# A change to a kernel

A Trainium2 kernel in raw Bass. Each change is traced through the code before it is run; then its result is given, and at the end why.

## The inputs

From the reference program:

~~~python
kernel_name = 'mk_xattn_seq_d2_seqx_r8_13e8ea'
~~~

The reference program's inputs, by name, type and shape:

~~~text
x: float32 [4, 256, 256]
ctx_2048: float32 [4, 512, 256]
mask_Bx1xSxS2_ff0: float32 [4, 1, 256, 512]
mask_BxS2_bf1: bool [4, 512]
L0_xattn_Wq: float32 [256, 256]
L0_xattn_bq: float32 [256]
L0_xattn_Wk: float32 [256, 64]
L0_xattn_bk: float32 [64]
L0_xattn_Wv: float32 [256, 64]
L0_xattn_bv: float32 [64]
L0_xattn_Wo: float32 [256, 256]
L0_xattn_bo: float32 [256]
L0_xattn_gamma: float32 [256]
L0_xattn_beta: float32 [256]
L1_xattn_ln1_w: float32 [256]
L1_xattn_ln1_b: float32 [256]
L1_xattn_q_w: float32 [256, 256]
L1_xattn_q_b: float32 [256]
L1_xattn_k_w: float32 [256, 256]
L1_xattn_k_b: float32 [256]
L1_xattn_v_w: float32 [256, 256]
L1_xattn_v_b: float32 [256]
L1_xattn_cproj_w: float32 [256, 256]
L1_xattn_cproj_b: float32 [256]
L1_xattn_ln2_w: float32 [256]
L1_xattn_ln2_b: float32 [256]
L1_xattn_fc_w: float32 [256, 1024]
L1_xattn_fc_b: float32 [1024]
L1_xattn_proj_w: float32 [1024, 256]
L1_xattn_proj_b: float32 [256]
~~~

## The kernel

This version passes the check below. Parts that the changes do not touch are left out, as marked.

~~~python
from contextlib import ExitStack
import numpy as np
import concourse.bass as bass
from concourse import mybir
ALU = mybir.AluOpType
ACT = mybir.ActivationFunctionType
AX = mybir.AxisListType
F32 = mybir.dt.float32
BF16 = mybir.dt.bfloat16
I32 = mybir.dt.int32
U8 = mybir.dt.uint8
B, LQ, LK, D = 4, 256, 512, 256
P = 128
QT, KT, C = LQ // P, LK // P, D // P
INNER = 4 * D
FT = INNER // P
HD = (8, 16)
NH = (32, 16)
NG = (8, 16)
KF = tuple(g * d for g, d in zip(NG, HD))
UH = 8
NU = tuple(h // UH for h in NH)
STEPS = 4
BANKS = 4
SR, TR = 3, 2
LAG = 8
PR = 3
VW = 32
Q_PART = (0, 0, 0, 1, 1, 2)
K_PART = (0, 1, 2, 0, 1, 0)
PAIRS = len(Q_PART)
PROD = tuple(PAIRS * d for d in HD)
M_ROW = 96
MASK_ROW = M_ROW + 3
HALVES, HALF = 2, 64
UG = NG[0] // HALVES
GH = NH[0] // NG[0]
H_ROWS = PROD[0]
HM_ROWS = PROD[0] + 3
BANK_ORDER = ((0, 2, 1, 3), (0, 1, 2, 3))
CS = 4
WIDE = UH * (LK + LQ)
SCALE = tuple(float(d) ** -0.5 for d in HD)
FAR = float(2.0 ** 127)
EPS = (1e-6, 1e-5, 1e-5)
GELU_CUBE = 0.044715
GELU_SCALE = 8.0 * GELU_CUBE * float(np.sqrt(2.0 / np.pi))
UNITS = [(0, b, u) for b in range(B) for u in range(NU[0])] + [(1, b, u) for b in range(B) for u in range(NU[1])]
L1_FIRST = B * NU[0]
BATCH_STEPS = NU[0] * STEPS
ALL = len(UNITS) * STEPS
LB = LAG * BANKS
SLOTS = ALL * BANKS
UNIT_SLOTS = STEPS * BANKS
BATCH_SLOTS = BATCH_STEPS * BANKS
L1_SLOT = L1_FIRST * UNIT_SLOTS
PV_AT = 1
BURST_AT, BURST = 3, 2
WARM = 18
SPACING = 6
EV_AT = 2
EVACUATE = [(STEPS * n + STEPS - 1 + LAG + 1) * BANKS + EV_AT for n in range(len(UNITS))]
LAST_PV = EVACUATE[-1]
NORM_AT = 3
AFFINE = 6
FULL_AT = 2
GELU_AT = (2, 3)
K1_AT = (4, BATCH_SLOTS + 8, 3 * BATCH_SLOTS - 40, 3 * BATCH_SLOTS)
DUE = {"k0": (0, 8, 76, 130), "q0": (0, 18, 88, 138), "v": (0, 44, 140, 200), "k1": (12, 96, 230, 250), "c0": (100,)}
MAX_AT = 7
FILL, GROUP = 4, 3
XR_AT = 8
WRITE_AT = 6
PARTS = {"k0": 4, "q0": 4, "v": 2, "k1": 4, "q1": 4, "c0": 4, "a": 1, "y": 1, "w": 4, "f": 4, "p": 8, "m": 1, "o": 1, "flag": 1}
def affine_at(t):
    t += NORM_AT
    return t if 1 <= t % UNIT_SLOTS <= 9 else UNIT_SLOTS * -(-t // UNIT_SLOTS) + 1
def centre_at(t):
    return affine_at(t) + AFFINE + 4
def parts_of(n):
    return PARTS[n] if n in PARTS else PARTS[n[:2]] if n[:2] in PARTS else PARTS[n[0]]
def schedule():
    used, pieces, order = {}, {}, []
    small = [(UNIT_SLOTS * (n + 1) + MAX_AT, "m", n) for n in range(len(UNITS))]
    small += [(EVACUATE[n] + 3, "o", n) for n in range(len(UNITS))]
    small.sort()
    large = [(n, b) for b in range(B) for n in ("k0", "q0", "v0", "v1", "v2", "v3", "k1_0", "k1_1")]
    for b in range(B):
        large += [(n, b) for n in ("a0", "w0", "y1", "q1", "a1", "w1", "y2", "f0", "f1", "f2", "f3", "p0", "p1")]
    large.append(("c0", 0))
    first = [(n, 0) for n in ("k0", "q0", "v0", "v1", "v2", "v3", "flag")]
    for op in first:
        order.append(op)
        pieces.setdefault(-1, []).extend((*op, a) for a in range(parts_of(op[0])))
        used[op] = -1
    large = [op for op in large if op not in first]
    def ready(n, b):
        last = {0: (b + 1) * NU[0] - 1, 1: L1_FIRST + (b + 1) * NU[1] - 1}
        after = {"k0": lambda: [(("k1_1", b - 2), 10)] if b > 1 else [],
                 "q0": lambda: [(("k0", b), 0), (("q0", b - 1), 12)], "v": lambda: [(("k0", b), 0)], "k1": lambda: [(("k0", b), 0)],
                 "a0": lambda: [(("o", last[0]), 2)] + ([(("q1", b - 1), 0)] if b else []), "w0": lambda: [(("a0", b), 1)],
                 "y1": lambda: [(("w0", b), centre_at(used["w0", b]) - used["w0", b] + 2)] if ("w0", b) in used else [(("w0", b), 0)], "q1": lambda: [(("y1", b), 1)],
                 "a1": lambda: [(("o", last[1]), 2), (("f3", b - 1) if b else ("q1", B - 1), 0)], "w1": lambda: [(("a1", b), 1)],
                 "y2": lambda: [(("w1", b), NORM_AT + 3)], "f": lambda: [(("y2", b), 1)] + ([(("p1", b - 1), 0)] if b else []) + [((f"f{i}", b), GELU_AT[1] if i + 2 == int(n[1]) else 0) for i in range(int(n[1]))],
                 "p": lambda: [(("f3", b), 1 if b == B - 1 else GELU_AT[1] + 2)] + [((f"p{i}", b), 0) for i in range(int(n[1]))], "c0": lambda: []}
        key = n if n in after else n[:2] if n[:2] in after else n[0]
        w = BATCH_SLOTS * (b - 1)
        second = 16 * (n == "k1_1")
        at = {"k0": w + (8 if b == 1 else -6), "q0": w, "v": w + 10, "k1": K1_AT[b] + second, "c0": 40}.get(key, 0)
        for op, d in after[key]():
            if op not in used:
                return None
            at = max(at, used[op] + d)
        return at
    def due(n, b):
        key = n if n in ("k0", "q0", "c0") else n[:2] if n[:2] == "k1" else n[0]
        if key in DUE:
            return DUE[key][b] + (16 * (n == "k1_1") if key == "k1" else 8 * int(n[1]) if key == "v" else 0)
        return (ready(n, b) or 0) + (2 if n[0] in "awy" else 16)
# ... lines 120 to 122 left out
    def next_bank(busy):
        if busy is not None:
            return 1 - bank_of[busy]
        return last_bank if bank_free[last_bank] < bank_free[1 - last_bank] else 1 - last_bank
    def start(op, busy):
        nonlocal last_bank
        bank = next_bank(busy)
        bank_of[op], last_bank = bank, bank
        order.append(op)
    def finish(op, k):
        used[op] = k + 1 + (done == k)
        bank_free[bank_of[op]] = used[op] + 2 + (FULL_AT + 1 if op[0][:2] in ("k0", "q0", "k1", "q1") else 2 if op[0] == "o" else 0)
# ... lines 135 to 174 left out
    for op in order:
        place[op] = (bank_of[op], seq[bank_of[op]])
        seq[bank_of[op]] += 1
    rank = {op: i for i, op in enumerate(order)}
    ops = sorted(((k, *op) for op, k in used.items()), key=lambda o: (o[0], rank[o[1], o[2]]))
    return ops, place, pieces, end
OPS, PLACE, PIECES, END = schedule()
AT = {(n, b): t for t, n, b in OPS}
SPLITS = [(AT[n, b], n, b) for _, n, b in OPS if n in ("k0", "q0", "k1_0", "k1_1", "q1")]
SPLIT = {(n, b): i for i, (_, n, b) in enumerate(SPLITS)}
def split_at(i):
    at = SPLITS[i][0]
    return at if at < 0 else at + FULL_AT + 1 if at % UNIT_SLOTS <= 5 else UNIT_SLOTS * -(-at // UNIT_SLOTS)
def outside(t, first, last):
    while first <= t % UNIT_SLOTS <= last:
        t += 1
    return t
def write_at(i):
    t = max(split_at(i) + WRITE_AT + 4 * (i > 0 and split_at(i) == split_at(i - 1)), SPLITS[i][0])
    return t if t < LB else outside(t, 4, MAX_AT + 1)
def reads():
    first = {}
# ... lines 197 to 199 left out
        _, b, u = UNITS[n]
        c = n - L1_FIRST
        used = n - CS + 1 if c >= CS else (B - 2 + c - 1) * NU[0] if c >= 2 else 0
        made = max(write_at(SPLIT[key, b]) for key in ("q1", f"k1_{u}"))
        first[1, n] = max(used * UNIT_SLOTS + LB if used else 0, made + 8 + 2 * u)
    at, taken = {}, set()
# ... lines 206 to 210 left out
        at[key] = t
    return at
def halves(i):
    return C if SPLITS[i][1][0] == "q" else 1
READS = reads()
def ops_at(t, names=None):
    return [(n, b) for s, n, b in OPS if s == t and (names is None or n in names)]
COL = {}
# ... lines 219 to 221 left out
NCOL = sum(w for _, w in COL.values())
ROW = {n: i for i, n in enumerate(("bo", "gamma", "beta", "cb", "pb"))}
def build(nc, xT, x, ctxT, mask, keymask, keymaskT, Wq0, Wk0, Wv, Wo0, Wq1, Wk1, Wc1, fcw, pjw, cols, rows, eye, out):
    with ExitStack() as ctx:
        def sb(name, shape, dt=F32):
            return ctx.enter_context(nc.sbuf_tensor(name, shape, dt))
        def sem(name):
            return ctx.enter_context(nc.semaphore(name))
# ... lines 230 to 232 left out
        wo0 = sb("wo0", [P, C, D])
        wq1 = sb("wq1", [P, C, D])
        wk1 = sb("wk1", [P, C, D])
        wc1 = sb("wc1", [P, C, D])
# ... lines 237 to 245 left out
        c0 = sb("c0", [P, 2, D])
# ... lines 247 to 273 left out
        fT = sb("fT", [P, C, LQ])
# ... lines 275 to 277 left out
        res = sb("res", [P, B, QT, D])
# ... lines 279 to 289 left out
        sc = [ctx.enter_context(nc.psum_tensor(f"sc{i}", [P, LK], F32)) for i in range(SR)]
        stb = [ctx.enter_context(nc.psum_tensor(f"st{i}", [P, LK], F32)) for i in range(TR)]
        outp = ctx.enter_context(nc.psum_tensor("outp", [P, LK], F32))
        misc = [ctx.enter_context(nc.psum_tensor(f"misc{i}", [P, LK], F32)) for i in range(2)]
        D_ROWS = (H_ROWS, MASK_ROW + 1)
        kd = tuple(nc.dram_tensor(f"kd{l}", [B, D_ROWS[l], NG[l], LK], BF16).ap() for l in range(2))
        qd = tuple(nc.dram_tensor(f"qd{l}", [B, D_ROWS[l], NH[l], LQ], BF16).ap() for l in range(2))
        def keys0(b):
            return stack0[:, b % 2, 0:UG * LK].rearrange("p (u k) -> p u k", u=UG)
        def queries0(b):
            return stack0[:, b % 2, UG * LK:WIDE].rearrange("p (h q) -> p h q", q=LQ)
        def slot1(n):
            return (n - L1_FIRST) % CS
        def queries1(n):
            s = slot1(n)
            if s < 2:
                return qs1[:, s]
            return stack0[:, s - 2, UH * LK:WIDE].rearrange("p (h t) -> p h t", h=UH)
        def keys1(n):
            s = slot1(n)
            if s < 2:
                return ks1[:, s]
            return stack0[:, s - 2, 0:UH * LK].rearrange("p (h t) -> p h t", h=UH)
        def half_rows(half, rows):
            return slice(half * HALF, half * HALF + rows)
        def score_place(k):
            layer = UNITS[k // (2 * UH)][0]
            c = k % (2 * UH)
            half = 1 - c % HALVES if layer == 0 else 0
            h, t = divmod(c // HALVES, QT) if layer == 0 else divmod(c, QT)
            return half, h, t
        W_COUNT = (3, 1, 1, 3, 1, 2, 1)
# ... lines 322 to 359 left out
        s_x1r = sem("x1_biased")
        s_h1r = sem("h1_biased")
        s_out = sem("out_written")
        s_hi = sem("first_high_parts_ready")
        s_gu = sem("gelu_cubic_ready")
        s_gt = sem("gelu_tanh_ready")
        s_g = sem("gelu_ready")
        FC = tuple(f"f{i}" for i in range(FT // 2))
        def gelus(n, b):
            return b * len(FC) + int(n[1]) + 1
        def gelu_pair(i):
            return g[:, 2 * i:2 * i + 2, :].rearrange("p k q -> p (k q)")
        def full(eng, n, b):
            bank, i = PLACE[n, b]
            eng.wait_ge(s_mf[bank], i + 1)
            return misc[bank]
        def take(eng, n, b):
            bank, i = PLACE[n, b]
            if i > 0:
                eng.wait_ge(s_me[bank], i)
            return misc[bank]
        def filled(ins, n, b):
            ins.then_inc(s_mf[PLACE[n, b][0]], 1)
        def freed(ins, n, b):
            return ins.then_inc(s_me[PLACE[n, b][0]], 1)
        def emptied(eng, b, *names):
            for n in names:
                bank, i = PLACE[n, b]
                eng.wait_ge(s_me[bank], i + 1)
        class Chain:
            def __init__(self, s):
                self.s, self.k = s, 0
            def link(self, eng, ins):
                ins.then_inc(self.s, 1)
                self.k += 1
                eng.wait_ge(self.s, self.k)
        def await_(eng, s, value):
            if value > 0:
                eng.wait_ge(s, value)
        def write_count(i):
            return sum(16 * PAIRS for k in range(i % PR, i + 1, PR))
        def stack0_count(b):
            return 16 * 2 * HALVES * (b // 2 + 1)
        def max_count(n):
            return sum(16 * HALVES if UNITS[k][0] == 0 else 16 for k in range(n % 2, n + 1, 2))
        MOMENTS = {**{(0, b): AT["w0", b] + 1 for b in range(B)}, **{(1, b): affine_at(AT["w0", b]) + AFFINE for b in range(B)},
                   **{(2, b): AT["w1", b] + 1 for b in range(B)}}
        CENTRE = {**{(0, b): affine_at(AT["w0", b]) for b in range(B)}, **{(1, b): centre_at(AT["w0", b]) for b in range(B)},
                  **{(2, b): AT["w1", b] + NORM_AT for b in range(B)}}
        NORM = {key: k for k, key in enumerate(sorted(MOMENTS, key=lambda key: (MOMENTS[key], key)))}
        def norms_at(table, t):
            return sorted(key for key in table if table[key] == t)
        centred = sorted((CENTRE[i, b], {1: "y1", 2: "y2"}[i], b) for i, b in CENTRE if i > 0)
        ZS = {(n, b): k for k, (_, n, b) in enumerate(centred)}
        FIRST = 2
        def parts_made(eng, i):
            if i < FIRST:
                eng.wait_ge(s_pt0, i + 1)
            else:
                eng.wait_ge(s_pt, i - FIRST + 1)
        def split(eng, chain, i):
            _, name, b = SPLITS[i]
            s, r = i % PR, KF[0] if name == "k0" else P
            emptied(eng, b, name)
            a, p3 = pf[0:r, s, :], parts[0:r, s]
            chain.link(eng, eng.tensor_tensor(a, a, p3[:, 0], ALU.subtract))
            chain.link(eng, eng.tensor_copy(p3[:, 1], a))
            eng.tensor_tensor(p3[:, 2], a, p3[:, 1], ALU.subtract).then_inc(s_pt0 if i < FIRST else s_pt, 1)
# ... lines 428 to 442 left out
        def written(eng, *names):
            for key in names:
                i = SPLIT[key]
                eng.wait_ge(s_wr[i % PR], write_count(i))
        HIGH = tuple(tuple(k for k in range(PAIRS) if part[k] == 0) for part in (K_PART, Q_PART))
        LOW = tuple(tuple(k for k in range(PAIRS) if part[k] != 0) for part in (K_PART, Q_PART))
        def c1(n, c=0, rows=P):
            k = COL[n][0] + c
            return col[0:rows, k:k + 1]
        def rowb(n):
            return row[:, ROW[n]:ROW[n] + 1, :].to_broadcast([P, QT, D])
        block = ctx.enter_context(nc.Block())
        @block.sync
        def _(sp):
            def load_ctx(b):
                sp.dma_start(cxT[:, b % 2], ctxT[b:b + 1].rearrange("o (c p) k -> p (o c) k", p=P)).then_inc(s_ctx[b % 2], 16)
            def load_xT(b):
                sp.dma_start(xTs[:], xT[b:b + 1].rearrange("o (c p) q -> p (o c) q", p=P)).then_inc(s_xT, 16)
            def load_x(b):
                sp.dma_start(xs[:], x[b:b + 1].rearrange("o (t p) d -> p (o t) d", p=P)).then_inc(s_x, 16)
            def write(i):
                parts_made(sp, i)
                write_pairs(sp, i, range(PAIRS))
# ... lines 466 to 493 left out
            def max_rows(n):
                layer, b, u = UNITS[n]
                emptied(sp, n, "m")
                if layer == 1:
                    sp.wait_ge(s_sf, (n + 1) * STEPS * BANKS)
                    sp.dma_start(queries1(n)[M_ROW:M_ROW + 3], mrows[:, n % 2, :]).then_inc(s_mi[n % 2], 16)
                    return
                w = 3 * 2 * UH // HALVES
                for half in range(HALVES):
                    r = half * HALF + H_ROWS
                    sp.dma_start(queries0(b)[r:r + 3, u * GH:(u + 1) * GH, :],
                                 mrows[half * w:(half + 1) * w, n % 2, :]).then_inc(s_mi[n % 2], 16)
            def constant_rows():
                n1 = 3 * NG[1]
                sp.wait_ge(s_dinit, 1)
                sp.wait_ge(s_kmr, 1)
                sp.dma_start(kd[1][:, M_ROW:MASK_ROW].rearrange("b r h t -> (r h) b t"),
                             ones[0:n1].unsqueeze(1).to_broadcast([n1, B, LK])).then_inc(s_rows, 16)
                sp.dma_start(kd[1][:, MASK_ROW:MASK_ROW + 1].rearrange("b r h t -> b (r h) t"),
                             kmrow[:].unsqueeze(1).to_broadcast([B, NG[1], LK])).then_inc(s_rows, 16)
                sp.dma_start(qd[1][:, M_ROW:MASK_ROW].rearrange("b r h t -> (r h) b t"),
                             zeros[0:n1].unsqueeze(1).to_broadcast([n1, B, LQ])).then_inc(s_rows, 16)
                sp.dma_start(qd[1][:, MASK_ROW:MASK_ROW + 1].rearrange("b r h t -> (r h) b t"),
                             ones[0:NH[1], 0:LQ].unsqueeze(1).to_broadcast([NH[1], B, LQ])).then_inc(s_rows, 16)
            def load(i, tile, src):
                sp.dma_start(tile[:], src).then_inc(s_w[i], 16)
# ... lines 520 to 543 left out
            for k in range(END + 1):
# ... lines 545 to 555 left out
                for n, b in ops_at(k - 1) if k > 0 else ():
# ... lines 557 to 565 left out
                    if n[0] == "p":
                        emptied(sp, b, n)
                        t = int(n[1])
                        sp.dma_start(out[b:b + 1, t * P:(t + 1) * P].rearrange("o p d -> (o p) d"), y[:, t, :]).then_inc(s_out, 16)
                if k == (BATCH_STEPS - 2) * BANKS:
                    constant_rows()
                if k == L1_SLOT + LB:
                    sp.wait_ge(s_tf, L1_SLOT)
                    sp.dma_start(wfc, fcw.rearrange("(c p) n -> p c n", p=P)).then_inc(s_w[5], 16)
                    sp.dma_start(wpj, pjw.rearrange("(c p) n -> p c n", p=P)).then_inc(s_w[5], 16)
            sp.wait_ge(s_out, 16 * QT * B)
        @block.gpsimd
        def _(pool):
# ... lines 579 to 591 left out
            def masks():
                pool.wait_ge(s_km, 32)
                setup.link(pool, pool.tensor_scalar(kmcol[:], kmcol8[:], FAR, -FAR, ALU.mult, ALU.add))
                pool.tensor_scalar(kmrow[:], kmrow8[:], FAR, -FAR, ALU.mult,
                                   ALU.add).then_inc(s_kmr, 1)
                pool.wait_ge(s_kmr, 1)
            def biases():
                for l, n in enumerate(("bv0", "bv1")):
                    for c in range(C):
                        last = pool.tensor_copy(bvb[:, l, c, :], c1(n, c).to_broadcast([P, P]))
                last.then_inc(s_const, 1)
            def split_maxima(n):
                layer, s = UNITS[n][0], n % 2
                pool.wait_ge(s_sr, (n + 1) * STEPS * BANKS)
                if n > 1:
                    emptied(pool, n - 2, "m")
                hs = HALVES if layer == 0 else 1
                p3 = mparts[:, s, :].rearrange("p (s i c) -> p i s c", s=hs, i=3)
                m, a = (t[:, s, :].rearrange("p (s c) -> p s c", s=hs) for t in (mx, mres))
                chain.link(pool, pool.tensor_copy(p3[:, 0], m))
                chain.link(pool, pool.tensor_tensor(a, m, p3[:, 0], ALU.subtract))
                chain.link(pool, pool.tensor_copy(p3[:, 1], a))
                pool.tensor_tensor(p3[:, 2], a, p3[:, 1], ALU.subtract).then_inc(s_mp, 1)
            def inv_std(b, i):
                pool.wait_ge(s_mv, NORM[i, b] + 1)
                chain.link(pool, pool.tensor_scalar(ve[:, i, :], mv[:, i, :, 1], EPS[i], None, ALU.add))
                pool.tensor_tensor(rstd[:, i, :], ve[:, i, :], halfm[:], ALU.pow).then_inc(s_rs, 1)
            def add_bias(b):
                emptied(pool, 0, "c0")
                pool.wait_ge(s_x, 16 * (b + 1))
                pool.tensor_tensor(xr[:], xs[:], c0[:, 0:1, :].to_broadcast([P, QT, D]), ALU.add).then_inc(s_xr, 1)
            def clamp(b):
                t = slice(b * QT, (b + 1) * QT)
                pool.tensor_scalar(mk[:, t], mk[:, t], -FAR, FAR, ALU.max, ALU.min).then_inc(s_mkc, 1)
            for i, (at, _, _) in enumerate(SPLITS):
                if at == -1 and i >= FIRST:
# ... lines 628 to 633 left out
            for k in range(END):
                if k % UNIT_SLOTS == 0 and 0 < k <= SLOTS:
                    split_maxima(k // UNIT_SLOTS - 1)
                for b in range(1, B):
                    if k == (b - 1) * BATCH_SLOTS + 2 * UNIT_SLOTS + MAX_AT:
                        clamp(b)
                for n, b in ops_at(k):
                    if n == "w1":
                        emptied(pool, b, "w1")
                        pool.tensor_tensor(res[:, b], h1[:], row[:, ROW["pb"]:ROW["pb"] + 1, :].to_broadcast([P, QT, D]),
                                           ALU.add).then_inc(s_h1r, 1)
                for i, b in norms_at(MOMENTS, k):
                    inv_std(b, i)
                for b in (b for i, b in norms_at(CENTRE, k) if i == 0):
                    pool.wait_ge(s_z0, b + 1)
                    chain.link(pool, pool.tensor_tensor(h0[:], z[:], rowb("gamma"), ALU.mult))
                    pool.tensor_tensor(x1[:], h0[:], rowb("beta"), ALU.add).then_inc(s_x1, 1)
                    pool.wait_ge(s_x1, b + 1)
                    pool.tensor_tensor(res[:, b], x1[:], c0[:, 1:2, :].to_broadcast([P, QT, D]),
                                       ALU.add).then_inc(s_x1r, 1)
                for i, (at, _, _) in enumerate(SPLITS):
                    if at >= 0 and split_at(i) == k:
                        split(pool, chain, i)
                b = k // BATCH_SLOTS - 1
# ... lines 658 to 660 left out
        def _(dve):
# ... lines 662 to 666 left out
            def find_mask():
                dve.wait_ge(s_mask, 16)
                dve.tensor_reduce(mabs[:], mk, AX.XY, ALU.max, apply_absolute_value=True).then_inc(s_fl, 1)
                m = full(dve, "flag", 0)
                freed(dve.tensor_reduce(flag[:], m[0:1, 0:P], AX.X, ALU.max), "flag", 0)
            def biases():
                m = full(dve, "c0", 0)
                for l, n in enumerate(("bo", "cb")):
                    ins = dve.tensor_tensor(c0[:, l, :], m[:, l * D:(l + 1) * D], row[:, ROW[n], :], ALU.add)
                freed(ins, "c0", 0)
            def maxima(k):
                n = k // (2 * UH)
                half, h, t = score_place(k)
                c = half * UH + h * QT + t
                if k % (2 * UH) == 0 and n > 1:
                    dve.wait_ge(s_mp, n - 1)
                dve.wait_ge(s_sf, k + 1)
                dve.tensor_reduce(mx[:, n % 2, c:c + 1], sc[k % SR][:], AX.X, ALU.max,
                                  negate=True).then_inc(s_sr, 1)
# ... lines 686 to 706 left out
            def moments(b, i, src):
                for t in range(QT):
                    ins = dve.bn_stats(st6[:, t, :], src[:, t, :])
                chain.link(dve, ins)
                for t in range(QT):
                    ins = dve.bn_aggr(mv[:, i, t, :], st6[:, t, :])
                ins.then_inc(s_mv, 1)
            def centre(b, i, src):
                dve.wait_ge(s_rs, NORM[i, b] + 1)
                for t in range(QT):
                    ins = dve.tensor_scalar(z[:, t, :], src[:, t, :], mv[:, i, t, 0:1], rstd[:, i, t:t + 1],
                                            ALU.subtract, ALU.mult)
                return ins
            def flat(a):
                return a.rearrange("p t d -> p (t d)")
            for i in range(FIRST):
                split(dve, chain, i)
            for t in range(-1, END):
                if 0 <= t < ALL * BANKS:
                    maxima(t)
                for n, b in ops_at(t):
# ... lines 728 to 733 left out
                    if n == "w0":
                        m = full(dve, n, b)
                        dve.wait_ge(s_xr, b + 1)
                        await_(dve, s_x1r, b)
                        freed(dve.tensor_tensor(flat(h0[:]), m[:], flat(xr[:]), ALU.add), n, b)
                    if n == "w1":
                        m = full(dve, n, b)
                        dve.wait_ge(s_x1r, B)
                        await_(dve, s_h1r, b)
                        freed(dve.tensor_tensor(flat(h1[:]), m[:], flat(res[:, b]), ALU.add), n, b)
                    if n[0] == "p":
                        m = full(dve, n, b)
                        q = int(n[1])
                        dve.wait_ge(s_h1r, b + 1)
                        await_(dve, s_out, 16 * QT * b)
                        freed(dve.tensor_tensor(y[:, q, :], m[:, 0:D], res[:, b, q, :], ALU.add), n, b)
                for n, b in ops_at(t - GELU_AT[1], FC):
                    if b < B - 1:
                        i = int(n[1])
                        x, w = gelu_pair(i), u[:, i % 2, :]
                        dve.wait_ge(s_gt, gelus(n, b))
                        dve.scalar_tensor_tensor(x, w, 1.0, x, ALU.add, ALU.mult).then_inc(s_g, 1)
                for n, b in ops_at(t, FC):
                    if b < B - 1:
                        i = int(n[1])
                        x, w = gelu_pair(i), u[:, i % 2, :]
                        await_(dve, s_g, gelus(n, b) - 2)
                        emptied(dve, b, n)
                        chain.link(dve, dve.tensor_tensor(w, x, x, ALU.mult))
                        dve.scalar_tensor_tensor(w, w, 1.0 / (4.0 * GELU_CUBE), x, ALU.add, ALU.mult).then_inc(s_gu, 1)
                for i, b in norms_at(MOMENTS, t):
                    if i == 1:
                        dve.wait_ge(s_x1, b + 1)
                    else:
                        emptied(dve, b, ("w0", "", "w1")[i])
                    moments(b, i, (h0, x1, h1)[i])
                for i, b in norms_at(CENTRE, t):
                    if i == 0:
                        if b > 0:
                            full(dve, "y1", b - 1)
                        centre(b, 0, h0).then_inc(s_z0, 1)
                    if i == 1:
                        centre(b, 1, x1).then_inc(s_z, 1)
                    if i == 2:
                        full(dve, "y2" if b else "y1", b - 1 if b else B - 1)
                        centre(b, 2, h1).then_inc(s_z, 1)
        @block.scalar
        def _(act):
            def load(i, tile, src):
                act.dma_start(tile[:], src).then_inc(s_w[i], 16)
            act.dma_start(wk0[:, 0:C * KF[0]].rearrange("p (c n) -> p c n", c=C),
                          Wk0.rearrange("(c p) n -> p c n", p=P)).then_inc(s_w[6], 16)
            load(0, wq0, Wq0.rearrange("(c p) n -> p c n", p=P))
# ... lines 787 to 791 left out
            def exp(k):
                s, x = k // BANKS, k % BANKS
                layer, b, _ = UNITS[s // STEPS]
                kt, j = s % STEPS, BANK_ORDER[layer][x]
                act.wait_ge(s_tf, k + 1)
                if x == 0:
                    await_(act, s_pv, s - 2)
                bias = kmcol[:, b * KT + kt:b * KT + kt + 1] if layer else 0.0
                act.activation(pt[:, s % 3, j, :], stb[k % TR][:], ACT.Exp, bias=bias).then_inc(s_ex, 1)
            def evacuate(n):
                act.wait_ge(s_pv, (n + 1) * STEPS)
                if n > 1:
                    full(act, "o", n - 2)
                act.copy(oT[:, n % 2, :], outp[:]).then_inc(s_oe, 1)
            def take_values(b, t):
                m = full(act, f"v{t}", b)
                act.copy(vs[0][:, b, t, :, 0:HD[0]], m[:, 0:KF[0]].rearrange("p (g d) -> p g d", d=HD[0]))
                ins = act.copy(vs[1][:, b, t, :, 0:HD[1]],
                               m[:, KF[0]:KF[0] + KF[1]].rearrange("p (g d) -> p g d", d=HD[1]))
                freed(ins, f"v{t}", b)
            def project(name, b, high):
                m = full(act, name, b)
                i = SPLIT[name, b]
                s = i % PR
                r = KF[0] if name == "k0" else P
                if high and i >= PR:
                    parts_made(act, i - PR)
                    act.wait_ge(s_wr[s], write_count(i - PR))
                to = parts[0:r, s, 0, :] if high else pf[0:r, s, :]
                if name[0] == "q":
                    l = int(name[1])
                    for c in range(C):
                        ins = act.activation(to[:, c * LQ:(c + 1) * LQ], m[:, c * LQ:(c + 1) * LQ], ACT.Identity,
                                             bias=colq[:, l, c:c + 1], scale=SCALE[l])
                else:
                    bias = c1("bk0", rows=r) if name == "k0" else c1("bk1", int(name[-1]))
                    ins = act.activation(to, m[0:r, :], ACT.Identity, bias=bias)
                if high and i < FIRST:
                    ins.then_inc(s_hi, 1)
                if not high:
                    freed(ins, name, b)
            def take_maxima(n):
                m = full(act, "m", n)[0:3 * 2 * UH, 0:P // 2].bitcast(BF16)
                s = n % 2
                if n > 1:
                    act.wait_ge(s_mi[s], max_count(n - 2))
                freed(act.copy(mrows[:, s, :], m), "m", n)
            def norm_affine(n, b, ln):
                m = full(act, n, b)
                for c in range(C):
                    ins = act.activation(fT[:, c, :], m[:, c * LQ:(c + 1) * LQ], ACT.Identity, bias=c1(ln + "b", c),
                                         scale=c1(ln + "w", c))
                freed(ins, n, b)
# ... lines 845 to 847 left out
            for t in range(-1, END):
# ... lines 849 to 854 left out
                for n, b in ops_at(t):
# ... lines 856 to 868 left out
                            act.dma_start(queries0(0)[half_rows(half, H_ROWS), 0:GH, :],
                                          qd[0][0, :, g0:g0 + GH, :]).then_inc(s_stu, 16)
                    if n == "m":
                        take_maxima(b)
                    if n in ("a0", "a1"):
                        m = full(act, n, b)
                        freed(act.copy(fT[:].rearrange("p c q -> p (c q)"), m[:]), n, b)
                    if n == "y1":
                        norm_affine(n, b, "ln1")
                    if n == "y2":
                        norm_affine(n, b, "ln2")
                    if n[0] == "f" and n != "flag":
                        m = full(act, n, b)
                        i = int(n[1])
                        for k in range(2):
                            o, x = g[:, 2 * i + k, :], m[:, k * LQ:(k + 1) * LQ]
                            if b == B - 1:
                                ins = act.activation(o, x, ACT.Gelu_apprx_tanh, bias=c1("fcb", 2 * i + k))
                            else:
                                ins = act.activation(o, x, ACT.Identity, bias=fcbh[:, 2 * i + k:2 * i + k + 1], scale=0.5)
                        freed(ins, n, b)
                for n, b in ops_at(t - FULL_AT) if t >= FULL_AT else ():
                    if (n, b) in SPLIT:
                        project(n, b, False)
                for n, b in ops_at(t - GELU_AT[0], FC):
                    if b < B - 1:
                        i = int(n[1])
                        act.wait_ge(s_gu, gelus(n, b))
                        act.activation(u[:, i % 2, :], u[:, i % 2, :], ACT.Tanh, scale=GELU_SCALE).then_inc(s_gt, 1)
        @block.tensor
        def _(pe):
            def scores(s, i, add_mask):
                n = s // STEPS
                layer, b, u = UNITS[n]
                if s % STEPS == 0 and i == 0:
                    if layer == 1:
                        pe.wait_ge(s_st1[slot1(n)], 32 * ((n - L1_FIRST) // CS + 1))
                    elif n == 0:
                        pe.wait_ge(s_stu, stack0_count(0))
                    elif n == 1 or u == 0:
                        pe.wait_ge(s_st0[b % 2], stack0_count(b))
                k = s * BANKS + i
                half, h, t = score_place(k)
                await_(pe, s_sr, k - SR + 1)
                more = add_mask and layer == 0
                if layer == 0:
                    r = half_rows(half, H_ROWS)
                    left, right = queries0(b)[r, u * GH + h, t * P:(t + 1) * P], keys0(b)[r, u, :]
                else:
                    r = slice(0, MASK_ROW + 1)
                    left, right = queries1(n)[r, h, t * P:(t + 1) * P], keys1(n)[r, h, :]
                ins = pe.matmul(sc[k % SR][:], left, right, start=True, stop=not more)
                if more:
                    ins = pe.matmul(sc[k % SR][:], ident[:], mk[:, b * QT + t, :], start=False, stop=True)
                ins.then_inc(s_sf, 1)
            def shifted(s, x, add_mask):
# ... lines 925 to 930 left out
                bank = stb[k % TR]
                await_(pe, s_ex, k - TR + 1)
                more = add_mask and layer == 0
                if layer == 0:
# ... lines 935 to 952 left out
            def values(s):
# ... lines 954 to 958 left out
                if kt == 0:
                    await_(pe, s_oe, n)
                    if u == 0 and layer == 0:
                        emptied(pe, b, *(f"v{t}" for t in range(KT)))
# ... lines 963 to 973 left out
                ins.then_inc(s_pv, 1)
            def turn(m, src):
                for c in range(C):
                    for t in range(QT):
                        ins = pe.transpose(m[:, c * LQ + t * P:c * LQ + (t + 1) * P], src[:, t, c * P:(c + 1) * P], ident[:])
                return ins
            def to_model(m, w, a):
                t, c = divmod(a, C)
                return pe.matmul(m[:, t * D:(t + 1) * D], fT[:, c, t * P:(t + 1) * P], w[:, c, :],
                                 start=c == 0, stop=c == C - 1)
            def queries(m, w, src, a):
                o, c = divmod(a, C)
                return pe.matmul(m[:, o * LQ:(o + 1) * LQ], w[:, c, o * P:(o + 1) * P], src[:, c, :],
                                 start=c == 0, stop=c == C - 1)
            def keys(m, w, b, a):
                h, c = divmod(a, C)
                h = slice(h * LQ, (h + 1) * LQ)
                return pe.matmul(m[:, h], w(c), cxT[:, b % 2, c, h], start=c == 0, stop=c == C - 1)
            def dense(n, b, a):
# ... lines 993 to 1032 left out
                elif n == "o":
                    pe.wait_ge(s_oe, b + 1)
                    for i in range(2 * QT):
                        ins = pe.transpose(m[:, i * P:(i + 1) * P], oT[:, b % 2, i * P:(i + 1) * P], ident[:])
                elif n in ("a0", "a1"):
                    layer = int(n[1])
                    first = b * NU[layer] + layer * L1_FIRST
                    for k in range(NU[layer]):
                        emptied(pe, first + k, "o")
                    ins = turn(m, att)
                elif n in ("w0", "w1"):
                    if a == 0:
                        emptied(pe, b, "a" + n[1])
                    ins = to_model(m, wo0 if n == "w0" else wc1, a)
                elif n in ("y1", "y2"):
                    pe.wait_ge(s_z, ZS[n, b] + 1)
                    ins = turn(m, z)
                elif n == "q1":
                    if a == 0:
                        if b == 0:
                            pe.wait_ge(s_w[4], 16 * W_COUNT[4])
                        emptied(pe, b, "y1")
                    ins = queries(m, wq1, fT, a)
                elif n[0] == "f":
                    if a == 0:
                        if b == 0:
                            pe.wait_ge(s_w[5], 16 * W_COUNT[5])
                        emptied(pe, b, "y2")
                    k, c = divmod(a, C)
                    o = 2 * int(n[1]) + k
                    ins = pe.matmul(m[:, k * LQ:(k + 1) * LQ], wfc[:, c, o * P:(o + 1) * P], fT[:, c, :],
                                    start=c == 0, stop=c == C - 1)
                else:
                    t = int(n[1])
                    if a == 0 and b < B - 1:
                        pe.wait_ge(s_g, (b + 1) * len(FC))
                    elif a == 0:
                        emptied(pe, b, *FC)
                    ins = pe.matmul(m[:, 0:D], g[:, a, t * P:(t + 1) * P], wpj[:, a, :], start=a == 0, stop=a == FT - 1)
                if a == parts_of(n) - 1:
                    filled(ins, n, b)
            def warm():
                pe.matmul(stb[0][:], ones[:, 0:P], ones[:], start=True, stop=True)
            def attention(add_mask):
# ... lines 1077 to 1102 left out
def kernel(**inputs):
# ... lines 1104 to 1108 left out
    def columns(v):
        return v.reshape(-1, P).T
# ... lines 1111 to 1131 left out
    args = [nc.dram_tensor(f"in_{n}", v.shape, mybir.dt.from_np(v.dtype), kind="ExternalInput").ap()
            for n, v in arrays.items()]
    out = nc.dram_tensor("out", (B, LQ, D), F32, kind="ExternalOutput").ap()
# ... lines 1135 to 1138 left out
~~~

## The check

Each version is built for the chip and then run in the instruction-level simulator with its race detector on. The run must end, and the outputs must be finite and agree with the reference within bounds. A version can fail by a data race, a semaphore race, a deadlock, NaN or inf, wrong values, a read of memory that it has not written, or a refusal by the build. The simulator fills memory that was never written with NaN and refuses most reads of bytes that still belong to an earlier tile.

## Change 1, to the kernel above

~~~diff
--- before.py
+++ after.py
@@ -65,6 +65,7 @@
 AFFINE = 6
 FULL_AT = 2
 GELU_AT = (2, 3)
+BY_TANH = SLOTS + LB - 3
 K1_AT = (4, BATCH_SLOTS + 8, 3 * BATCH_SLOTS - 40, 3 * BATCH_SLOTS)
 DUE = {"k0": (0, 8, 76, 130), "q0": (0, 18, 88, 138), "v": (0, 44, 140, 200), "k1": (12, 96, 230, 250), "c0": (100,)}
 MAX_AT = 7
@@ -82,7 +83,7 @@
 def schedule():
     used, pieces, order = {}, {}, []
     small = [(UNIT_SLOTS * (n + 1) + MAX_AT, "m", n) for n in range(len(UNITS))]
-    small += [(EVACUATE[n] + 3, "o", n) for n in range(len(UNITS))]
+    small += [(EVACUATE[n] + (3 if n < len(UNITS) - 1 else 1), "o", n) for n in range(len(UNITS))]
     small.sort()
     large = [(n, b) for b in range(B) for n in ("k0", "q0", "v0", "v1", "v2", "v3", "k1_0", "k1_1")]
     for b in range(B):
@@ -98,11 +99,11 @@
         last = {0: (b + 1) * NU[0] - 1, 1: L1_FIRST + (b + 1) * NU[1] - 1}
         after = {"k0": lambda: [(("k1_1", b - 2), 10)] if b > 1 else [],
                  "q0": lambda: [(("k0", b), 0), (("q0", b - 1), 12)], "v": lambda: [(("k0", b), 0)], "k1": lambda: [(("k0", b), 0)],
-                 "a0": lambda: [(("o", last[0]), 2)] + ([(("q1", b - 1), 0)] if b else []), "w0": lambda: [(("a0", b), 1)],
-                 "y1": lambda: [(("w0", b), centre_at(used["w0", b]) - used["w0", b] + 2)] if ("w0", b) in used else [(("w0", b), 0)], "q1": lambda: [(("y1", b), 1)],
-                 "a1": lambda: [(("o", last[1]), 2), (("f3", b - 1) if b else ("q1", B - 1), 0)], "w1": lambda: [(("a1", b), 1)],
-                 "y2": lambda: [(("w1", b), NORM_AT + 3)], "f": lambda: [(("y2", b), 1)] + ([(("p1", b - 1), 0)] if b else []) + [((f"f{i}", b), GELU_AT[1] if i + 2 == int(n[1]) else 0) for i in range(int(n[1]))],
-                 "p": lambda: [(("f3", b), 1 if b == B - 1 else GELU_AT[1] + 2)] + [((f"p{i}", b), 0) for i in range(int(n[1]))], "c0": lambda: []}
+                 "a0": lambda: [(("o", last[0]), 2)] + ([(("q1", b - 1), 0)] if b else []), "w0": lambda: [(("a0", b), 2)],
+                 "y1": lambda: [(("w0", b), centre_at(used["w0", b]) - used["w0", b] + 2)] if ("w0", b) in used else [(("w0", b), 0)], "q1": lambda: [(("y1", b), 2)],
+                 "a1": lambda: [(("o", last[1]), 2 - (b == B - 1)), (("f2" if b == B - 1 else "f3", b - 1) if b else ("q1", B - 1), 0)], "w1": lambda: [(("a1", b), 2)] + ([(("f3", b - 1), 0)] if b == B - 1 else []),
+                 "y2": lambda: [(("w1", b), NORM_AT + 3 if b < B - 1 else 1)], "f": lambda: [(("y2", b), 2 if b < B - 1 else 1)] + ([(("p1", b - 1), 0)] if b else []) + [((f"f{i}", b), GELU_AT[1] if i + 2 == int(n[1]) else 0) for i in range(int(n[1]))],
+                 "p": lambda: [(("f3", b), 1 if used[f"f3", b] > BY_TANH else GELU_AT[1] + 2) if ("f3", b) in used else (("f3", b), 0)] + [((f"p{i}", b), 0) for i in range(int(n[1]))], "c0": lambda: []}
         key = n if n in after else n[:2] if n[:2] in after else n[0]
         w = BATCH_SLOTS * (b - 1)
         second = 16 * (n == "k1_1")
@@ -184,7 +185,13 @@
 SPLIT = {(n, b): i for i, (_, n, b) in enumerate(SPLITS)}
 def split_at(i):
     at = SPLITS[i][0]
-    return at if at < 0 else at + FULL_AT + 1 if at % UNIT_SLOTS <= 5 else UNIT_SLOTS * -(-at // UNIT_SLOTS)
+    if at < 0:
+        return at
+    t = at + FULL_AT + 1 if at % UNIT_SLOTS <= 5 else UNIT_SLOTS * -(-at // UNIT_SLOTS)
+    for c in sorted(f(AT["w0", b]) for b in range(B) for f in (affine_at, centre_at)):
+        if t - 1 <= c <= t + 4:
+            t = c + 1
+    return t
 def outside(t, first, last):
     while first <= t % UNIT_SLOTS <= last:
         t += 1
@@ -365,8 +372,10 @@
         s_gt = sem("gelu_tanh_ready")
         s_g = sem("gelu_ready")
         FC = tuple(f"f{i}" for i in range(FT // 2))
+        tanhs = sorted((AT[n, b], n, b) for b in range(B) for n in FC if AT[n, b] <= BY_TANH)
+        TANHS = {(n, b): i for i, (_, n, b) in enumerate(tanhs)}
         def gelus(n, b):
-            return b * len(FC) + int(n[1]) + 1
+            return TANHS[n, b] + 1
         def gelu_pair(i):
             return g[:, 2 * i:2 * i + 2, :].rearrange("p k q -> p (k q)")
         def full(eng, n, b):
@@ -403,9 +412,9 @@
         def max_count(n):
             return sum(16 * HALVES if UNITS[k][0] == 0 else 16 for k in range(n % 2, n + 1, 2))
         MOMENTS = {**{(0, b): AT["w0", b] + 1 for b in range(B)}, **{(1, b): affine_at(AT["w0", b]) + AFFINE for b in range(B)},
-                   **{(2, b): AT["w1", b] + 1 for b in range(B)}}
+                   **{(2, b): AT["w1", b] + (b < B - 1) for b in range(B)}}
         CENTRE = {**{(0, b): affine_at(AT["w0", b]) for b in range(B)}, **{(1, b): centre_at(AT["w0", b]) for b in range(B)},
-                  **{(2, b): AT["w1", b] + NORM_AT for b in range(B)}}
+                  **{(2, b): AT["w1", b] + (NORM_AT if b < B - 1 else 1) for b in range(B)}}
         NORM = {key: k for k, key in enumerate(sorted(MOMENTS, key=lambda key: (MOMENTS[key], key)))}
         def norms_at(table, t):
             return sorted(key for key in table if table[key] == t)
@@ -637,13 +646,13 @@
                 for b in range(1, B):
                     if k == (b - 1) * BATCH_SLOTS + 2 * UNIT_SLOTS + MAX_AT:
                         clamp(b)
+                for i, b in norms_at(MOMENTS, k):
+                    inv_std(b, i)
                 for n, b in ops_at(k):
                     if n == "w1":
                         emptied(pool, b, "w1")
                         pool.tensor_tensor(res[:, b], h1[:], row[:, ROW["pb"]:ROW["pb"] + 1, :].to_broadcast([P, QT, D]),
                                            ALU.add).then_inc(s_h1r, 1)
-                for i, b in norms_at(MOMENTS, k):
-                    inv_std(b, i)
                 for b in (b for i, b in norms_at(CENTRE, k) if i == 0):
                     pool.wait_ge(s_z0, b + 1)
                     chain.link(pool, pool.tensor_tensor(h0[:], z[:], rowb("gamma"), ALU.mult))
@@ -741,22 +750,16 @@
                         dve.wait_ge(s_x1r, B)
                         await_(dve, s_h1r, b)
                         freed(dve.tensor_tensor(flat(h1[:]), m[:], flat(res[:, b]), ALU.add), n, b)
-                    if n[0] == "p":
-                        m = full(dve, n, b)
-                        q = int(n[1])
-                        dve.wait_ge(s_h1r, b + 1)
-                        await_(dve, s_out, 16 * QT * b)
-                        freed(dve.tensor_tensor(y[:, q, :], m[:, 0:D], res[:, b, q, :], ALU.add), n, b)
                 for n, b in ops_at(t - GELU_AT[1], FC):
-                    if b < B - 1:
+                    if (n, b) in TANHS:
                         i = int(n[1])
-                        x, w = gelu_pair(i), u[:, i % 2, :]
+                        x, w = gelu_pair(i), u[:, TANHS[n, b] % 2, :]
                         dve.wait_ge(s_gt, gelus(n, b))
                         dve.scalar_tensor_tensor(x, w, 1.0, x, ALU.add, ALU.mult).then_inc(s_g, 1)
                 for n, b in ops_at(t, FC):
-                    if b < B - 1:
+                    if (n, b) in TANHS:
                         i = int(n[1])
-                        x, w = gelu_pair(i), u[:, i % 2, :]
+                        x, w = gelu_pair(i), u[:, TANHS[n, b] % 2, :]
                         await_(dve, s_g, gelus(n, b) - 2)
                         emptied(dve, b, n)
                         chain.link(dve, dve.tensor_tensor(w, x, x, ALU.mult))
@@ -777,6 +780,12 @@
                     if i == 2:
                         full(dve, "y2" if b else "y1", b - 1 if b else B - 1)
                         centre(b, 2, h1).then_inc(s_z, 1)
+                for n, b in ops_at(t, ("p0", "p1")):
+                    m = full(dve, n, b)
+                    q = int(n[1])
+                    dve.wait_ge(s_h1r, b + 1)
+                    await_(dve, s_out, 16 * QT * b)
+                    freed(dve.tensor_tensor(y[:, q, :], m[:, 0:D], res[:, b, q, :], ALU.add), n, b)
         @block.scalar
         def _(act):
             def load(i, tile, src):
@@ -882,7 +891,7 @@
                         i = int(n[1])
                         for k in range(2):
                             o, x = g[:, 2 * i + k, :], m[:, k * LQ:(k + 1) * LQ]
-                            if b == B - 1:
+                            if (n, b) not in TANHS:
                                 ins = act.activation(o, x, ACT.Gelu_apprx_tanh, bias=c1("fcb", 2 * i + k))
                             else:
                                 ins = act.activation(o, x, ACT.Identity, bias=fcbh[:, 2 * i + k:2 * i + k + 1], scale=0.5)
@@ -891,10 +900,10 @@
                     if (n, b) in SPLIT:
                         project(n, b, False)
                 for n, b in ops_at(t - GELU_AT[0], FC):
-                    if b < B - 1:
-                        i = int(n[1])
+                    if (n, b) in TANHS:
+                        i = TANHS[n, b] % 2
                         act.wait_ge(s_gu, gelus(n, b))
-                        act.activation(u[:, i % 2, :], u[:, i % 2, :], ACT.Tanh, scale=GELU_SCALE).then_inc(s_gt, 1)
+                        act.activation(u[:, i, :], u[:, i, :], ACT.Tanh, scale=GELU_SCALE).then_inc(s_gt, 1)
         @block.tensor
         def _(pe):
             def scores(s, i, add_mask):
@@ -1064,10 +1073,9 @@
                                     start=c == 0, stop=c == C - 1)
                 else:
                     t = int(n[1])
-                    if a == 0 and b < B - 1:
-                        pe.wait_ge(s_g, (b + 1) * len(FC))
-                    elif a == 0:
-                        emptied(pe, b, *FC)
+                    if a == 0:
+                        await_(pe, s_g, max((gelus(f, c) for f, c in TANHS if c == b), default=0))
+                        emptied(pe, b, *(f for f in FC if (f, b) not in TANHS))
                     ins = pe.matmul(m[:, 0:D], g[:, a, t * P:(t + 1) * P], wpj[:, a, :], start=a == 0, stop=a == FT - 1)
                 if a == parts_of(n) - 1:
                     filled(ins, n, b)
~~~

### Trace

1. Hunks in order.
 - `BY_TANH = SLOTS + LB - 3` is new.
 - The last `o` is requested at `EVACUATE + 1`.
 - `after` changes the delays of w0, y1 to q1, a1, w1, y2, f and p. For b = 3, a1 follows `f2` of batch 2 in place of `f3`, and w1 gains `f3`.
 - `split_at` pushes splits past the affine and centre slots of w0.
 - `TANHS` indexes s_gu, s_gt, s_g and the two `u` slots.
 - MOMENTS and CENTRE of (2, 3) move one and two slots earlier.
 - On gpsimd, `inv_std` moves before the w1 residual.
 - On vector, the `p` evacuation moves to the end of the slot.
 - Scalar and PE choose tanh or Gelu by membership in TANHS.

2. Constants. There are 16 + 8 = 24 units, so SLOTS = 384, LB = 32 and BY_TANH = 413. EVACUATE[n] = 16n + 50, so EVACUATE[23] = 418. The last `o` moves from 421 to 419. Its PE piece runs `pe.wait_ge(s_oe, b + 1)` = 24. The increment comes from scalar's `evacuate(23)`, which needs `s_pv` ≥ 96 from PE value matmuls. Those belong to steps up to 95, before slot 419. `full(act, "o", 21)` is long past. The exact slot of scalar's call is left out. The PE piece only stalls, provided scalar needs nothing that PE issues after it. Operations that scalar takes at slot t were finished by PE at slot t - 1 or earlier, as `used[op] = k + 1 + (done == k)` shows. No cycle appears.

3. Split order. Does `split_at` stay monotone? Gpsimd increments `s_pt` in program order, and `parts_made` reads a count by index. The base maps 16m+5 to 16m+8 and 16m+6 to 16m+16, so it is monotone. Each adjustment maps t in [c-4, c+1] to c+1 and leaves c-5 and c+2 alone, so it is monotone too. The c list is the same for every i. For equal slots the loop over `enumerate(SPLITS)` keeps index order, and the count closes.

4. Later splits against the three-slot ring. Scalar's `project` for i waits `parts_made(act, i - PR)` and `s_wr[s]` ≥ `write_count(i - PR)` before writing parts. Data is therefore protected whatever the slot. `write_at` and `reads` derive from `split_at`, so writes and layer-1 reads move with it (`made + 8 + 2 * u`). Through the ring, a hang would need three later splits packed between a split and its delayed write. The tables K1_AT and DUE put k1_0 and k1_1 sixteen slots apart. Part of `reads` is left out; its printed layer-1 half follows the delay.

5. Semaphore counts of the tanh path. For batches 0 and 1 `gelus` gives 1..8, as b*4 + i + 1 did, because f of batch b follows p1 of b-1. For batch 2 only those with AT ≤ 413 are counted. Vector, scalar and vector again all test `(n, b) in TANHS` and wait on the same index, and the increments of s_gu, s_gt and s_g follow AT order. `u[:, TANHS % 2]` is reused two entries later, behind `await_(dve, s_g, gelus(n, b) - 2)`. The increment for it sits in vector's slot AT + 3. The f rule gives f(i+2) at least `GELU_AT[1]` = 3 after f(i), and the finishing loop stands before the starting loop. No self-wait results.

6. A mixed batch 2: is all of g ready before p0? PE waits `s_g` for the largest TANHS count of that batch, then `emptied` for every FC name outside TANHS. In the second case scalar writes g with Gelu and bias `fcb`, and `freed` is attached to the second activation, behind the first on the same engine. The Trainium skill (PSUM page) calls the ScalarE queue strict FIFO, and both writes precede the completion counted. For batch 3 no name is in TANHS, so `default=0` makes `await_` skip and all four `emptied` apply. All of g is covered.

7. Can the shortened `p` delay lock vector against PE? Take f2 at 413: its final vector instruction is in slot 416. If f3 lands at 414, p0 may start at 415 and wait on s_g, and its own evacuation is at 416 or later. Inside slot 416 the finishing loop for `t - GELU_AT[1]` now stands before the moved p block, so vector releases s_g first and then waits `full` for p. With the old position this would have locked if p's own evacuation fell in slot 416; the move excludes that order.

8. The moved p block against moments and centre. Centre waits for gpsimd's `s_rs` and, for i = 0 with b > 0 and for i = 2, also for an earlier y1 or y2; moments wait for `s_x1` or for w0 or w1 emptied. Gpsimd's `inv_std` needs `s_mv`, produced by vector in the same slot before p. None of these waits for a p bank to be freed. `y` is still guarded by `await_(dve, s_out, 16 * QT * b)`, whose DMAs belong to earlier p slots.

9. The normalisation of (2, 3). Let w1 be at W. In slot W vector writes h1, frees it, then runs moments behind `emptied(dve, b, "w1")`. Gpsimd at W first waits s_mv and computes rstd, then waits for w1 emptied and writes res. Vector centres at W + 1 behind `s_rs`. PE's y2 starts at W + 1 or later and waits s_z; everything vector waits for up to slot W + 1 was issued by PE in slot W or earlier. No cycle forms. NORM and ZS are re-sorted from the same tables. res is written only after h1 has consumed it, and p waits `s_h1r`.

10. The removed edge a1(3) after f3(2). `fT` is a single buffer. f3 reads `fT[:, c, :]` on PE, and scalar's a1 copy overwrites it. Could the a1 copy land before f3's matmuls? It waits only for a1's transposes. If f3 is issued before a1, the Trainium skill (TensorE page) says matmuls start and complete in program order, and transposes are matmuls there, so `full(act, "a1", 3)` covers f3's reads. If a1 is issued first, the values are wrong.

11. Which is issued first? The main loop of `schedule` is left out. The printed `start`, `finish` and `done` suggest that a large operation normally follows another, with small ones using the other bank. o(23) is used at about 420, so a1(3) is ready near 421. o(21) is requested at 389, which puts a1(2) near 392, w1 and y2 near 402, and f0 from about 404. f3(2) becomes ready once f2 is done and f1 is three slots old, likely before 421, with attention over at 416. Then f3 is taken first, and the relaxed edge only lets a1 start in the slot where f3 ends. A late f2 would expose the fault, because a1's due is ready + 2 against f3's + 16. The added edge from f3 to w1 does not itself protect the copy.

12. The other delays. w0 + 2 and q1 + 2 only lengthen. a1(3) with delay 1 still has `emptied(pe, first + k, "o")`, and f(3) has `emptied(pe, b, "y2")`. Writing g for f0(3) follows p1(2) in PE order through `full`. Names such as `AT` exist before `split_at` is called, and the p lambda checks `in used` before indexing.

13. Weighing. Counts, buffers and same-slot orders close on printed lines. The riskiest access is scalar's a1(3) write of fT against f3(2), held by `full(act, "a1", 3)` and PE order when f3 is issued first, as the slot estimate favours. The forecast is a pass, with that placement as the main doubt.

Verdict before the run: it passes the check (chance of passing: 75 in 100).

### Result

The version failed with a data race.

~~~text
RaceCondition: Single-core race (core 0)
READ(fT) without proper synchronization with prior op WRITE(fT) which is Activation instruction #585, but this READ is only synchronized with Activation instructions through #584.
Prior Instruction I-3290 : ACT TensorCopy wait:S[misc_full0]>=64 out=[dt.float32@fT_set:[[512, 128], [1, 512]]] in=[dt.float32@misc0_set:[[512, 128], [1, 512]]]  update:S[misc_read0]++1
Current Instruction I-10190 :  PE Matmult wait:S[misc_read1]>=56 out=[dt.float32@misc1_set:[[512, 128], [1, 256]]] in=[dt.float32@fT_set:[[512, 128], [1, 256]], dt.float32@wmlp_set+768:[[4096, 128], [1, 128]]] start_tensor_calc=True stop_tensor_calc=False tile_size=(128, 128) tile_position=(0, 0) 
~~~

## Trying a fix

Step 10 names this fault; step 11 bet on the other order. I-3290 is a1(3)'s copy into `fT`; I-10190, at weight offset 768 = 6 * 128, is the first matmul of f3(2). A repair must restore f3 before a1, since `fT` is single.

~~~diff
--- before.py
+++ after.py
@@ -102,5 +102,5 @@
                  "a0": lambda: [(("o", last[0]), 2)] + ([(("q1", b - 1), 0)] if b else []), "w0": lambda: [(("a0", b), 2)],
                  "y1": lambda: [(("w0", b), centre_at(used["w0", b]) - used["w0", b] + 2)] if ("w0", b) in used else [(("w0", b), 0)], "q1": lambda: [(("y1", b), 2)],
-                 "a1": lambda: [(("o", last[1]), 2 - (b == B - 1)), (("f2" if b == B - 1 else "f3", b - 1) if b else ("q1", B - 1), 0)], "w1": lambda: [(("a1", b), 2)] + ([(("f3", b - 1), 0)] if b == B - 1 else []),
+                 "a1": lambda: [(("o", last[1]), 2 - (b == B - 1)), (("f3", b - 1) if b else ("q1", B - 1), 0)], "w1": lambda: [(("a1", b), 2)] + ([(("f3", b - 1), 0)] if b == B - 1 else []),
                  "y2": lambda: [(("w1", b), NORM_AT + 3 if b < B - 1 else 1)], "f": lambda: [(("y2", b), 2 if b < B - 1 else 1)] + ([(("p1", b - 1), 0)] if b else []) + [((f"f{i}", b), GELU_AT[1] if i + 2 == int(n[1]) else 0) for i in range(int(n[1]))],
                  "p": lambda: [(("f3", b), 1 if used[f"f3", b] > BY_TANH else GELU_AT[1] + 2) if ("f3", b) in used else (("f3", b), 0)] + [((f"p{i}", b), 0) for i in range(int(n[1]))], "c0": lambda: []}
~~~

With the f3 edge back, a1(3) is placed only after f3(2), and `full(act, "a1", 3)` then covers the reads of `fT` by PE order. The w1 edge becomes redundant and stays. f3 does not depend on a1, so the placement cannot stall on itself. The remaining risk is a shifted tail: the mixed tanh and Gelu operations of batch 2, or a same-slot wait that the first race hid. Chance of passing: 82 in 100.

The patched version passed the check.

The run confirms that the restored f3 edge closes the race; the patched version was not run on a chip. The message names no batch: batches 3 and 2 are inferred from the change, which drops the f3 edge only for `b == B - 1`. The main loop that applies `ready` is left out, so the placement after the patch is read from the edge and the passing run, not traced. The patch cures the fault and gives up a1(3) before f3(2), leaving the added w1 edge redundant. "A repair must restore f3 before a1" is too strong: a destination other than `fT` for this copy, read by w1(3), would also keep f3's operand. No other hunk was tested alone.

## Why change 1 failed

The rule is in the code: one `fT` buffer, with no wait between its new writer and an outstanding reader. In the passing kernel the edge `("f3", b - 1)` protected the copy, through PE order and the `full` wait. On a chip (not run) f3(2) could multiply a1(3)'s data in place of the normalised input of its own batch: the Trainium skill's overview page says engines run in parallel and synchronize only through semaphores.

The trace in hindsight. Step 10 found the hazard: "If a1 is issued first, the values are wrong." Step 11 dismissed it with "likely before 421" and "Then f3 is taken first", an estimate made without the main loop of `schedule`, which is left out. It named the later deadline, `+ 16` against `+ 2` for a1, and the forecast kept the placement as its main doubt, but gave that doubt too little weight. Step 13 rested the pass on it, and its statement that buffers close on printed lines did not hold for `fT`.

The printed edges pointed to the answer. With f3 always first, replacing `f3` by `f2` would gain little, and the new w1 edge `[(("f3", b - 1), 0)]` would be redundant, as it is in the patched version. That edge makes sense when a1 comes before f3, and it guards w1, not the copy into `fT`.

Step 11's remark that the relaxed edge "only lets a1 start in the slot where f3 ends" rested on the same premise: the edge no longer names f3, so it also lets a1 start before f3 does.

To carry over. When a scheduling edge is relaxed, list the buffers it guarded and assume the newly allowed order occurs unless a printed edge or wait forbids it. An edge added to a later operation in the same change is a sign that this order is intended.
